# A change to a kernel

A Trainium2 kernel in raw Bass. Each change is traced through the code before it is run; then its result is given, and at the end why.

## The inputs

From the reference program:

~~~python
kernel_name = 'mk_prb_d1_jaxref_r4_e74d09'
~~~

The reference program's inputs, by name, type and shape:

~~~text
L0_attn_x: float32 [4, 2048, 256]
L0_attn_Wq: float32 [256, 256]
L0_attn_bq: float32 [256]
L0_attn_Wk: float32 [256, 256]
L0_attn_bk: float32 [256]
L0_attn_Wv: float32 [256, 256]
L0_attn_bv: float32 [256]
L0_attn_Wo: float32 [256, 256]
L0_attn_bo: float32 [256]
L0_ffn_k0: bool [512, 1024]
L0_ffn_k1: bool [1024, 1024]
L0_ffn_k2: bool [1024, 256]
L0_ffn_s0: float32 []
L0_ffn_s1: float32 []
L0_ffn_s2: float32 []
~~~

## The kernel

This version passes the check below. Parts that the changes do not touch are left out, as marked.

~~~python
from contextlib import ExitStack
import numpy as np
import concourse.bass as bass
from concourse import mybir
ALU = mybir.AluOpType
ACT = mybir.ActivationFunctionType
AX = mybir.AxisListType
F32 = mybir.dt.float32
F32R = mybir.dt.float32r
BF16 = mybir.dt.bfloat16
U8 = mybir.dt.uint8
I32 = mybir.dt.int32
P = 128
B, N, D, H = 4, 2048, 256, 16
DH = D // H
T = B * N
G = B * H
F = 1024
C = 512
NC = T // C
CB = N // C
TT = C // P
DT = D // P
FT = F // P
KT = N // P
PARTS = 2
AUG = 3 * DH
ROWS = AUG + PARTS
EPS = 1e-5
ADDED = 2
SCALE = 1.0 / float(np.sqrt(np.float32(D)))
SAFE = 40.0
THETA = 10000.0
HEADS = 4
PASSES = G // HEADS
STEPS = HEADS * KT
PBUF = 4
BANKS = 3
FFN_FROM = 2
PIECES = 4
ACT_TURN = 25
SPLIT_AT = 44
SUMS = 2 * FT
GROUPS = SUMS + TT
def turns(with_projection):
    tasks = [(n, m, 1.0) for n in range(FT) for m in range(2 * DT)]
    if with_projection:
        tasks += [(GROUPS + t, m, 2.0) for t in range(TT) for m in range(DT)]
    tasks += [(FT + n, m, 1.0) for n in range(FT) for m in range(2 * FT)]
    tasks += [(SUMS + t, m, 0.5) for t in range(TT) for m in range(2 * FT)]
    size = {n: max(m for k, m, _ in tasks if k == n) + 1 for n, _, _ in tasks}
    rate = sum(cost for _, _, cost in tasks) / STEPS
    by_step, ends, spent, at = [], [], 0.0, 0
    for s in range(STEPS + FFN_FROM):
        turn = []
        while at < len(tasks) and (spent < rate * (s + 1 - FFN_FROM) - 1e-6 or s == STEPS + FFN_FROM - 1):
            turn.append(tasks[at][:2])
            spent += tasks[at][2]
            at += 1
        by_step.append(turn)
        ends.append([n for n, m in turn if m == size[n] - 1])
    order = [n for end in ends for n in end]
    return by_step, ends, {n: k for k, n in enumerate(order)}
TURNS, ENDS, ORDER = zip(*(turns(p) for p in (False, True)))
def groups_before(i, projects):
    return (GROUPS + TT) * i - CB * TT if projects else GROUPS * i
def ahead(b, r, n):
    return (b, r + n) if r + n < CB else (b + 1, r + n - CB)
def exists(last_batch, r, n):
    return not last_batch or r + n < CB
def prepare(nc, a, w, scratch):
    ctx = ExitStack()
    with ctx:
        def sb(name, shape, dt):
            return ctx.enter_context(nc.sbuf_tensor(name, shape, dt))
        def sem(name):
            return ctx.enter_context(nc.semaphore(name))
        x_chunk = sb("x_chunk", [P, 2, TT, D], F32)
        stats = sb("stats", [P, 2, TT, 6], F32)
        mean2 = sb("mean2", [P, 2, TT], F32)
        diff = sb("diff", [P, 2, TT], F32)
        var = sb("var", [P, 2, TT], F32)
        eps = sb("eps", [P, 1], F32)
        minus_one = sb("minus_one", [P, 1], F32)
        std = sb("std", [P, 2, TT], F32)
        rstd = sb("rstd", [P, 2, TT], F32)
        shift_ln = sb("shift_ln", [P, 2, TT], F32)
        xn = sb("xn", [P, 2, TT, D], F32)
# ... lines 89 to 105 left out
        k0 = sb("k0", [P, 2 * DT, F], U8)
        k1 = sb("k1", [P, FT, F], U8)
        k2 = sb("k2", [P, FT, D], U8)
        d0 = sb("d0", [P, DT, F], BF16)
        s_in = sb("s_in", [P, 3], F32)
        sign = sb("sign", [P, 3], F32)
        size = sb("size", [P, 3], F32)
        sign2 = sb("sign2", [P, 3], F32)
        sign_n = sb("sign_n", [P, 3], F32)
# ... lines 115 to 124 left out
        ps_t = ctx.enter_context(nc.psum_tensor("ps_t", [P, DT, C], F32))
        ps_p = ctx.enter_context(nc.psum_tensor("ps_p", [P, 2, C], F32))
        ps_v = ctx.enter_context(nc.psum_tensor("ps_v", [P, TT, D], F32))
        ps_n = ctx.enter_context(nc.psum_tensor("ps_n", [P, 2, C], F32))
# ... lines 129 to 178 left out
        def _(sp):
            sp.dma_start(ident[:], a["ident"]).then_inc(ident_loaded, 16)
            for n, name in enumerate(("Wq", "Wk")):
                sp.dma_start(wqk[:, n], a[name].rearrange("(k p) n -> p k n", p=P)).then_inc(weights_loaded, 16)
            for n, name in enumerate(("bq", "bk")):
                sp.dma_start(bqk[:, n], a[name].rearrange("(m p) -> p m", p=P), allow_slow_non_contiguous=True).then_inc(weights_loaded, 16)
            sp.dma_start(per_head_f[:], a["per_head"]).then_inc(weights_loaded, 16)
            sp.dma_start(wv[:], a["Wv"].rearrange("(k p) n -> p k n", p=P)).then_inc(weights_loaded, 16)
            sp.dma_start(cos[:], a["cos"]).then_inc(tables_loaded, 16)
            sp.dma_start(sin[:], a["sin"]).then_inc(tables_loaded, 16)
            for n, name in enumerate(("s0", "s1", "s2")):
                sp.dma_start(s_in[:, n:n + 1], a[name].broadcast_to([P, 1])).then_inc(ffn_loaded, 16)
            sp.dma_start(k0[:], a["k0"].rearrange("(k p) n -> p k n", p=P)).then_inc(ffn_loaded, 16)
# ... lines 192 to 200 left out
            with sp.Fori(0, B) as b:
                for r in range(CB):
# ... lines 203 to 205 left out
                    for j in range(4):
# ... lines 207 to 210 left out
                        sp.wait_ge(parts_ready, 16 * b + (4 * r + j + 3))
                        sp.dma_start((q_out if j < DT else k_out)[b, j % DT, r], parts[:, j % 2].bitcast(F32)).then_inc(parts_stored[j % 2], 16)
            sp.wait_ge(fill_ready, 2)
            sp.dma_start(scratch["shift"][0], fill[:].bitcast(F32)).then_inc(fill_stored, 16)
# ... lines 215 to 223 left out
            def deviation(n, u):
                act.wait_ge(var_ready, n + 1)
                nc.scalar.activation(std[:, u], var[:, u], ACT.Sqrt, bias=eps[:, 0:1], scale=1.0 / D).then_inc(std_ready, 1)
            def normalise(b, r):
                u = r % 2
                act.wait_ge(ln_ready, 4 * b + (r + 1))
                act.wait_ge(xn_used, 4 * b + (r + 1))
                for t in range(TT):
                    last = nc.scalar.activation(xn[:, u, t], x_chunk[:, u, t], ACT.Identity,
                                                bias=shift_ln[:, u, t:t + 1], scale=rstd[:, u, t:t + 1])
                last.then_inc(xn_ready, 1)
            def load_x(b, r, then):
                u = r % 2
                act.wait_ge(xn_ready, 4 * b + (r + 1))
                act.dma_start(x_chunk[:, u], x_c[then[0], then[1]]).then_inc(chunk_loaded[u], 16)
            def transposed(b, r):
                u = r % 2
                act.wait_ge(xn_used, 4 * b + (r + 3))
                act.wait_ge(xnT_stored[u], 32 * b + 16 * (r // 2 + 1))
                nc.scalar.activation(xnT[:, u].rearrange("p k n -> p (k n)"), ps_t[:].rearrange("p k n -> p (k n)"),
                                     ACT.Copy).then_inc(xnT_ready, 1)
# ... lines 245 to 290 left out
        def _(pe):
            def turn(b, r):
                u = r % 2
                pe.wait_ge(xn_ready, 4 * b + (r + 1))
                for t in range(TT):
                    for k in range(DT):
                        last = nc.tensor.transpose(ps_t[:, k, t * P:(t + 1) * P], xn[:, u, t, k * P:(k + 1) * P], ident[:])
                last.then_inc(xn_used, 1)
# ... lines 299 to 329 left out
            pe.wait_ge(worst_ready, 1)
            nc.tensor.transpose(ps_t[0:1, 0, 0:P], worst[:], ident[:]).then_inc(worst_turned, 1)
            pe.wait_ge(bound_ready, 1)
            nc.tensor.matmul(ps_t[0:G, 1, 0:1], ones[:], bound[:], start=True, stop=True).then_inc(bound_spread, 1)
        @block.gpsimd
        def _(pool):
            pool.wait_ge(tables_loaded, 32)
            pool.sem_inc(turn_done, 8)
            with pool.Fori(0, B) as b:
                for r in range(CB):
                    for j in range(4):
# ... lines 341 to 343 left out
                        if j == ADDED + 1:
                            pool.wait_ge(turn_done, 16 * b + (n + 7))
                        nc.gpsimd.tensor_tensor(by_cos[:, j % 2], qk[:, n % 8], cos[:, at], ALU.mult).then_inc(turn_step, 1)
                        pool.wait_ge(swap_done, 16 * b + (n + 1))
                        nc.gpsimd.tensor_tensor(swapped[:, j % 2], swapped[:, j % 2], sin[:, at], ALU.mult).then_inc(turn_step, 1)
                        if j == ADDED:
                            continue
# ... lines 351 to 356 left out
        def _(dve):
            steps = [0]
            def done(ins, on=None):
                steps[0] += 1
                ins.then_inc(bound_step, 1)
                dve.wait_ge(bound_step, steps[0])
# ... lines 363 to 386 left out
            def factors(bb, rr):
                u, n = rr % 2, 4 * bb + rr
                dve.wait_ge(std_ready, n + 1)
                nc.vector.reciprocal(rstd[:, u], std[:, u]).then_inc(rstd_done, 1)
                dve.wait_ge(rstd_done, n + 1)
                nc.vector.scalar_tensor_tensor(out=shift_ln[:, u], in0=mean2[:, u], scalar=-0.5, in1=rstd[:, u],
                                               op0=ALU.mult, op1=ALU.mult).then_inc(ln_ready, 1)
# ... lines 394 to 396 left out
            nc.vector.tensor_copy(per_head[:], per_head_f[:]).then_inc(consts_ready, 1)
            def swap(b, n):
                dve.wait_ge(qk_ready, 16 * b + (n + 1))
                dve.wait_ge(turn_done, 16 * b + (n + 7))
                dve.sem_inc(swap_begun, 1)
                nc.vector.stream_shuffle(swapped[:, n % 2], qk[:, n % 8], [i ^ 1 for i in range(32)]).then_inc(swap_done, 1)
            def keep_norms(b, r):
                dve.wait_ge(norm_done, 4 * b + (r + 2))
                dve.wait_ge(norm_used, 4 * b + (r + 2))
                nc.vector.tensor_tensor(norms[:], norms[:], ps_n[:, r % 2], ALU.max).then_inc(norm_used, 1)
            def split(b, n):
                x, p = turned[:, n % 2], parts[:, n % 2]
                if n % 4 == ADDED:
                    dve.wait_ge(turn_done, 16 * b + (n + 8))
                    dve.wait_ge(turn_step, 32 * b + (2 * n + 2))
                    dve.wait_ge(parts_ready, 16 * b + (n + 1))
                    nc.vector.tensor_tensor(x, by_cos[:, n % 2], swapped[:, n % 2], ALU.add).then_inc(turn_done, 1)
                dve.wait_ge(turn_done, 16 * b + (n + 9))
                dve.wait_ge(parts_stored[n % 2], 128 * b + 16 * (n // 2 + 1))
                nc.vector.tensor_copy(p[:, 0], x).then_inc(split_step, 1)
                dve.wait_ge(split_step, 16 * b + (n + 1))
                nc.vector.tensor_tensor(p[:, 1], x, p[:, 0].bitcast(F32), ALU.subtract).then_inc(parts_ready, 1)
            def bound_scores():
                dve.wait_ge(worst_turned, 1)
                done(nc.vector.tensor_copy(worst_row[:], ps_t[0:1, 0, 0:P]))
                done(nc.vector.tensor_tensor(prod[:], worst_row[:, 0:P // 2], worst_row[:, P // 2:P], ALU.mult))
                nc.vector.tensor_reduce(bound2[:], prod[:], AX.X, ALU.max).then_inc(bound2_ready, 1)
                dve.wait_ge(bound2_ready, 1)
                nc.vector.tensor_scalar(w["loose"][:], bound2[:], (SAFE / SCALE) ** 2, 0.0, ALU.is_le, ALU.is_equal).then_inc(fill_ready, 1)
            def spread_bound():
                dve.wait_ge(bound_spread, 1)
                done(nc.vector.tensor_scalar(bcol[:], ps_t[0:G, 1, 0:1], -1.0, None, ALU.mult))
                nc.vector.tensor_scalar(fill[:], zero[:].bitcast(F32), bcol[:, 0:1], None, ALU.add).then_inc(fill_ready, 1)
            def batch(b, last_batch):
                for r in range(CB):
# ... lines 432 to 439 left out
                    if exists(last_batch, r, 2):
                        factors(*ahead(b, r, 2))
                    if not another:
                        keep_norms(b, r)
                        dve.wait_ge(norm_used, NC + 2)
                        nc.vector.tensor_reduce(worst[:], norms[:], AX.X, ALU.max).then_inc(worst_ready, 1)
                        split(b, n + 2)
                        bound_scores()
                    else:
                        split(b, n + 2)
                    if another:
                        keep_norms(b, r)
                        swap(b, n + 4)
                    split(b, n + 3)
                    if another:
                        swap(b, n + 5)
                    else:
                        spread_bound()
            sums(0, 1)
            swap(0, 0)
            factors(0, 1)
            swap(0, 1)
            dve.wait_ge(ffn_loaded, 16 * 6)
            nc.vector.tensor_tensor(d0[:], k0[:, 0:DT], k0[:, DT:2 * DT], ALU.subtract).then_inc(d0_ready, 1)
            done(nc.vector.tensor_scalar(sign2[:], s_in[:], 0.0, 2.0, ALU.is_ge, ALU.mult))
            done(nc.vector.tensor_scalar(sign[:], sign2[:], -1.0, None, ALU.add))
            done(nc.vector.tensor_tensor(size[:], s_in[:], sign[:], ALU.mult))
            done(nc.vector.tensor_scalar(sign2[:], sign[:], 2.0, None, ALU.mult))
            done(nc.vector.tensor_scalar(scale01[:], size[:, 0:1], size[:, 1:2], 8.0, ALU.mult, ALU.mult))
            done(nc.vector.tensor_tensor(w["scale"][:], scale01[:], s_in[:, 2:3], ALU.mult))
            nc.vector.tensor_scalar(sign_n[:], sign[:], -1.0, None, ALU.mult).then_inc(signs_ready, 1)
            with dve.Fori(0, B - 1) as b:
                batch(b, False)
            batch(B - 1, True)
def maxima(nc, w, scratch):
    ctx = ExitStack()
    with ctx:
        def sb(name, shape, dt):
            return ctx.enter_context(nc.sbuf_tensor(name, shape, dt))
        def sem(name):
            return ctx.enter_context(nc.semaphore(name))
# ... lines 481 to 484 left out
        ps = ctx.enter_context(nc.psum_tensor("ps_max", [P, 2, N], F32))
# ... lines 486 to 494 left out
        def _(sp):
            loose = sp.value_load(w["loose"][0:1, 0:1], min_val=0, max_val=1)
            with sp.If(loose > 0):
                with sp.Fori(0, G) as g:
# ... lines 499 to 505 left out
                    for n in range(PARTS):
                        sp.dma_start(shift_out[g, n], parts[:, n].bitcast(F32), allow_slow_non_contiguous=True).then_inc(shift_stored, 16)
                sp.wait_ge(shift_stored, 16 * PARTS * (G + 1))
        @block.tensor
        def _(pe):
            loose = pe.value_load(w["loose"][0:1, 0:1], min_val=0, max_val=1)
            with pe.If(loose > 0):
                pe.sem_inc(scores_ready, KT)
                with pe.Fori(0, G) as g:
                    pe.wait_ge(rows_loaded, 16 * 4 * g + 16 * 4)
                    for t in range(KT):
                        pe.wait_ge(scores_used, KT * g + (t + 1))
                        for c in range(CB):
                            last = nc.tensor.matmul(ps[:, t % 2, c * C:(c + 1) * C], q_rows[:, t * P:(t + 1) * P],
                                                    k_rows[:, c * C:(c + 1) * C], start=True, stop=True)
                        last.then_inc(scores_ready, 1)
                pe.wait_ge(scores_used, KT * G + 2)
        @block.vector
        def _(dve):
            loose = dve.value_load(w["loose"][0:1, 0:1], min_val=0, max_val=1)
            with dve.If(loose > 0):
                dve.sem_inc(scores_used, 2)
                dve.sem_inc(shift_stored, 16 * PARTS)
                with dve.Fori(0, G) as g:
                    for t in range(KT):
                        dve.wait_ge(scores_ready, KT * g + (KT + t + 1))
                        nc.vector.tensor_reduce(least[:, t:t + 1], ps[:, t % 2], AX.X, ALU.max, negate=True).then_inc(scores_used, 1)
                    dve.wait_ge(scores_used, KT * g + (KT + 2))
                    dve.wait_ge(shift_stored, 16 * PARTS * g + 16 * PARTS)
# ... lines 535 to 537 left out
GROUP_ROWS = P // 2
LOADS = 2 * (2 + 4)
def heads_of(scratch):
    return (scratch[name].rearrange("a (g d) n -> g a d n", d=DH) for name in ("k", "q"))
def load_rows(sp, scratch, g, q_rows, k_rows, loaded):
    k_head, q_head = heads_of(scratch)
    shift = scratch["shift"].rearrange("a g (h w n) -> g w a h n", w=2, n=C)
    q_half = scratch["q"].rearrange("a (g d) (h w n) -> g a w d h n", d=DH, w=2, n=C)
    for w in range(2):
        at = GROUP_ROWS * w
        sp.dma_start(k_rows[at:at + 2 * DH, :].bitcast(F32), k_head[g]).then_inc(loaded, 16)
        sp.dma_start(k_rows[at + 2 * DH:at + AUG, :].bitcast(F32), k_head[g, 0]).then_inc(loaded, 16)
        sp.dma_start(q_rows[at:at + DH].bitcast(F32), q_half[g, 0, w]).then_inc(loaded, 16)
        sp.dma_start(q_rows[at + DH:at + 2 * DH].bitcast(F32), q_half[g, 0, w]).then_inc(loaded, 16)
        sp.dma_start(q_rows[at + 2 * DH:at + AUG].bitcast(F32), q_half[g, 1, w]).then_inc(loaded, 16)
        sp.dma_start(q_rows[at + AUG:at + ROWS].bitcast(F32), shift[g, w]).then_inc(loaded, 16)
def attend(nc, a, w, scratch, out):
    ctx = ExitStack()
    with ctx:
        def sb(name, shape, dt):
            return ctx.enter_context(nc.sbuf_tensor(name, shape, dt))
        def sem(name):
            return ctx.enter_context(nc.semaphore(name))
# ... lines 561 to 565 left out
        sums = sb("sums", [P, 2, C], F32)
        xT = sb("xT", [P, DT, C], F32)
        xT_hi = sb("xT_hi", [P, DT, C], F32R)
        xT_lo = sb("xT_lo", [P, DT, C], F32R)
        h1_hi = sb("h1_hi", [P, FT, C], F32R)
        h1_lo = sb("h1_lo", [P, FT, C], F32R)
        h2_hi = sb("h2_hi", [P, FT, C], F32R)
        h2_lo = sb("h2_lo", [P, FT, C], F32R)
        rest = sb("rest_sum", [P, TT, D], F32)
        bo = sb("bo", [P, D], F32)
        wo = sb("wo", [P, DT, D], F32)
        bv = sb("bv", [P, DT], F32)
        headsT = sb("headsT", [P, DT, C], F32)
        y = sb("y", [P, TT, D], F32)
        bv_wide = y[:, 0].rearrange("p (k n) -> p k n", k=DT)
        last_headsT = probs[:, :, 0:DT * C].rearrange("p r (k n) -> p r k n", k=DT)
        last_y = probs[:, :, DT * C:DT * C + TT * D].rearrange("p r (t d) -> p r t d", t=TT)
        ps_s = ctx.enter_context(nc.psum_tensor("ps_s", [P, 2, 2, C], F32))
        ps_o = ctx.enter_context(nc.psum_tensor("ps_o", [P, C], F32))
        ps_f = ctx.enter_context(nc.psum_tensor("ps_f", [P, BANKS, C], F32))
        rows_loaded = [sem(f"rows_loaded{u}") for u in range(2)]
        v_loaded = [sem(f"v_loaded{u}") for u in range(2)]
        consts_loaded = sem("out_consts_loaded")
        xT_loaded = sem("xT_loaded")
        x_loaded = sem("x_loaded")
        y_loaded = sem("y_loaded")
        last_loaded = [sem(f"last_loaded{r}") for r in range(CB)]
        bv_spread = sem("bv_spread")
        bias_made = sem("bias_made")
        bias_ready = sem("bias_ready")
        rows_set = sem("rows_set")
        ones_set = sem("ones_set")
        turn_begun = sem("turn_begun")
        scores_ready = sem("scores_ready")
        probs_ready = sem("probs_ready")
        pv_done = sem("pv_done")
        raw_ready = sem("raw_ready")
        tail_begun = sem("tail_begun")
        sums_spread = sem("sums_spread")
        sums_inverted = sem("sums_inverted")
        heads_ready = sem("heads_ready")
        heads_stored = [sem(f"heads_stored{u}") for u in range(2)]
        xT_high = sem("xT_high")
        xT_split = sem("xT_split")
        group_done = sem("group_done")
        high_ready = sem("high_ready")
        group_used = sem("group_used")
        rest_ready = sem("rest_ready")
        rest_stored = sem("rest_stored")
        y_stored = sem("y_stored")
        last_done = sem("last_done")
        last_ready = sem("last_ready")
        v_src = scratch["v"]
        out_rows = scratch["heads"].rearrange("(g d) n -> g d n", d=DH)
        xT_src = scratch["xnT"].rearrange("(b r) (k p) n -> b r p k n", r=CB, p=P)
        x_src = a["x"].rearrange("b (r t p) d -> b r p t d", p=P, t=TT)
        rest_out = scratch["rest"].rearrange("(b r t p) d -> b r p t d", b=B, p=P, t=TT)
        heads_src = scratch["heads"].rearrange("(b k p) (r n) -> b r p k n", b=B, p=P, n=C)
        y_out = out.rearrange("b (r t p) d -> b r p t d", p=P, t=TT)
        block = ctx.enter_context(nc.Block())
        @block.sync
        def _(sp):
            def load_head(g, u):
                load_rows(sp, scratch, g, q_rows[:, u], k_rows[:, u], rows_loaded[u])
            def load_v(g, u):
                sp.dma_start(v_ones[:, u, :, 0:DH], v_src[g]).then_inc(v_loaded[u], 16)
            def store_head(i, j):
                u = j % 2
                sp.wait_ge(heads_ready, HEADS * i + (j + 1))
                for c in range(CB):
                    sp.dma_start(out_rows[HEADS * i + j, :, c * C:(c + 1) * C], heads[32 * c:32 * c + DH, u]).then_inc(heads_stored[u], 16)
            def one_pass(b, r, last):
                i = CB * b + r
                projects = not (type(b) is int and b == 0)
                sp.wait_ge(rest_stored, 16 * i + 16)
                sp.sem_inc(turn_begun, 1)
                sp.dma_start(rest[:], x_src[b, r]).then_inc(x_loaded, 16)
                if projects:
                    for u in range(2):
                        sp.wait_ge(heads_stored[u], 2 * 16 * CB * CB * b + 16 * CB)
                        sp.sem_inc(turn_begun, 1)
                    sp.wait_ge(y_stored, 16 * i - 16 * (CB - 1))
                    sp.sem_inc(turn_begun, 1)
                    sp.dma_start(headsT[:], heads_src[b - 1, r]).then_inc(y_loaded, 16)
                    sp.dma_start(y[:], rest_out[b - 1, r]).then_inc(y_loaded, 16)
                for j in range(HEADS):
                    u = j % 2
                    if not last or j < 2:
                        sp.wait_ge(scores_ready, 2 * STEPS * i + 2 * KT * (j + 1))
                        load_head(HEADS * i + (j + 2), u)
                        sp.wait_ge(pv_done, STEPS * i + (KT * (j + 1) + PBUF))
                        sp.sem_inc(turn_begun, 1)
                        load_v(HEADS * i + (j + 2), u)
                    if j == 1 and not last:
                        sp.wait_ge(xT_split, i + 1)
                        sp.sem_inc(turn_begun, 1)
                        sp.dma_start(xT[:], xT_src[b, r + 1] if r < CB - 1 else xT_src[b + 1, 0]).then_inc(xT_loaded, 16)
                    if j == 2 and projects:
                        sp.wait_ge(group_used, groups_before(i, True) + (ORDER[True][GROUPS + TT - 1] + 1 + BANKS))
                        sp.sem_inc(turn_begun, 1)
                        sp.dma_start(y_out[b - 1, r], y[:]).then_inc(y_stored, 16)
                    if j >= 1:
                        store_head(i, j - 1)
                sp.wait_ge(group_used, groups_before(i, projects) + (len(ORDER[projects]) + BANKS))
                sp.sem_inc(turn_begun, 1)
                sp.dma_start(rest_out[b, r], rest[:]).then_inc(rest_stored, 16)
                store_head(i, HEADS - 1)
            sp.wait_ge(rows_set, 1)
            load_head(0, 0)
            sp.dma_start(bo[:], a["bo"].rearrange("(o n) -> o n", o=1).broadcast_to([P, D])).then_inc(consts_loaded, 16)
            sp.dma_start(bv[:], a["bv"].rearrange("(k p) -> p k", p=P), allow_slow_non_contiguous=True).then_inc(consts_loaded, 16)
            sp.dma_start(wo[:], a["Wo"].rearrange("(k p) n -> p k n", p=P)).then_inc(consts_loaded, 16)
            load_v(0, 0)
            sp.dma_start(xT[:], xT_src[0, 0]).then_inc(xT_loaded, 16)
# ... lines 680 to 685 left out
            for r in range(CB):
                one_pass(0, r, False)
            with sp.Fori(1, B - 1) as b:
                for r in range(CB):
                    one_pass(b, r, False)
            for r in range(CB):
                one_pass(B - 1, r, r == CB - 1)
# ... lines 693 to 703 left out
        def _(act):
            def exponentials(i, s):
                for half in range(2):
                    act.wait_ge(scores_ready, 2 * STEPS * i + (2 * s + half + 1))
                    if half == 0:
                        act.wait_ge(pv_done, STEPS * i + (s + 1))
                    nc.scalar.activation(probs[:, s % PBUF, half * 2 * C:(half + 1) * 2 * C],
                                         ps_s[:, half].rearrange("p c n -> p (c n)"), ACT.Exp, scale=SCALE).then_inc(probs_ready, 1)
            for s in range(ACT_TURN):
                exponentials(0, s)
            with act.Fori(0, PASSES - 1) as i:
                for s in range(ACT_TURN, STEPS + ACT_TURN):
                    exponentials(i, s)
            for s in range(ACT_TURN, STEPS):
                exponentials(PASSES - 1, s)
        @block.tensor
        def _(pe):
            def scores(i, s, half):
                j, t = s // KT, s % KT
                u = j % 2
                if t == 0 and half == 0:
                    pe.wait_ge(rows_loaded[u], 16 * LOADS * 2 * i + 16 * LOADS * (j // 2 + 1))
                pe.wait_ge(probs_ready, 2 * STEPS * i + (2 * s + half + 1))
                for w in range(2):
                    rows = slice(GROUP_ROWS * w, GROUP_ROWS * w + ROWS)
                    last = nc.tensor.matmul(ps_s[:, half, w], k_rows[rows, u, t * P:(t + 1) * P],
                                            q_rows[rows, u, half], start=True, stop=True)
                last.then_inc(scores_ready, 1)
            def weigh(i, s):
                j, t = s // KT, s % KT
                u = j % 2
                if t == 0 and s == 0:
                    pe.wait_ge(ones_set, 1)
                if t == 0:
                    pe.wait_ge(v_loaded[u], 32 * i + 16 * (j // 2 + 1))
                    pe.wait_ge(raw_ready, HEADS * i + (j + 2))
                pe.wait_ge(probs_ready, 2 * STEPS * i + (2 * s + 4))
                for c in range(CB):
                    last = nc.tensor.matmul(ps_o[32 * c:32 * c + 2 * DH], v_ones[:, u, t], probs[:, s % PBUF, c * C:(c + 1) * C],
                                            start=(t == 0), stop=(t == KT - 1))
                last.then_inc(pv_done, 1)
            def beside(i, projects, n, m):
                k_th = ORDER[projects][n]
                before = groups_before(i, projects)
                bank = k_th % BANKS
                if m == 0:
                    pe.wait_ge(group_used, before + (k_th + 2 if k_th < BANKS - 1 else k_th + 1))
                    if n == 0:
                        pe.wait_ge(xT_split, i + 1)
                    if n == FT or n == SUMS:
                        pe.wait_ge(group_used, before + (ORDER[projects][n - 2] + 1 + BANKS))
                    if n == GROUPS:
                        pe.wait_ge(y_loaded, 32 * i - 32 * (CB - 1))
                if m == 2 * (FT - 1) and (n == FT or n == SUMS):
                    pe.wait_ge(group_used, before + (ORDER[projects][n - 1] + 1 + BANKS))
                if n < FT:
                    k, x, wt = m // 2, (xT_hi, xT_lo)[m % 2], w["w0"]
                    to, lhs, rhs, size = ps_f[:, bank], wt[:, k, n * P:(n + 1) * P], x[:, k], 2 * DT
                elif n < SUMS:
                    k, x, wt = m // 2, (h1_hi, h1_lo)[m % 2], w["w1"]
                    to, lhs, rhs, size = ps_f[:, bank], wt[:, k, (n - FT) * P:(n - FT + 1) * P], x[:, k], 2 * FT
                elif n < GROUPS:
                    k, x, t = m // 2, (h2_hi, h2_lo)[m % 2], n - SUMS
                    to, lhs, rhs, size = ps_f[:, bank, 0:D], x[:, k, t * P:(t + 1) * P], w["w2"][:, k], 2 * FT
                else:
                    t = n - GROUPS
                    to, lhs, rhs, size = ps_f[:, bank, 0:D], headsT[:, m, t * P:(t + 1) * P], wo[:, m], DT
                last = nc.tensor.matmul(to, lhs, rhs, start=(m == 0), stop=(m == size - 1))
                if m == size - 1:
                    last.then_inc(group_done, 1)
            def one_pass(i, projects, last=False):
                for s in range(FFN_FROM, STEPS + FFN_FROM, 2):
                    ahead_of = s < STEPS or not last
                    if ahead_of:
                        scores(i, s, 0)
                        scores(i, s, 1)
                    for n, m in TURNS[projects][s]:
                        beside(i, projects, n, m)
                    if ahead_of:
                        scores(i, s + 1, 0)
                    for n, m in TURNS[projects][s + 1]:
                        beside(i, projects, n, m)
                    if ahead_of:
                        scores(i, s + 1, 1)
                    weigh(i, s - 2)
                    weigh(i, s - 1)
            pe.sem_inc(pv_done, PBUF)
            for s in range(FFN_FROM):
                for half in range(2):
                    scores(0, s, half)
            pe.wait_ge(consts_loaded, 48)
            pe.wait_ge(bv_spread, 1)
            for k in range(DT):
                last = nc.tensor.matmul(ps_f[:, 0, 0:D], bv_wide[:, k], wo[:, k], start=(k == 0), stop=(k == DT - 1))
            last.then_inc(bias_made, 1)
            with pe.Fori(0, CB) as i:
                one_pass(i, False)
            with pe.Fori(CB, PASSES - 1) as i:
                one_pass(i, True)
            one_pass(PASSES - 1, True, last=True)
            pe.wait_ge(group_used, groups_before(PASSES, True) + BANKS)
            pe.wait_ge(raw_ready, G + 2)
            for r in range(CB):
                pe.wait_ge(last_loaded[r], 32)
                for t in range(TT):
                    if r > 0:
                        pe.wait_ge(last_ready, TT * (r - 1) + t + 1)
                    bank = (ps_f[:, t] if t < BANKS else ps_o)[:, 0:D]
                    for k in range(DT):
                        last = nc.tensor.matmul(bank, last_headsT[:, r, k, t * P:(t + 1) * P], wo[:, k], start=(k == 0), stop=(k == DT - 1))
                    last.then_inc(last_done, 1)
        @block.gpsimd
        def _(pool):
            nc.gpsimd.memset(v_ones[:, :, :, DH:2 * DH], 1.0).then_inc(ones_set, 1)
            pool.sem_inc(probs_ready, 2)
            pool.wait_ge(bias_ready, 1)
            def one_pass(i):
                for j in range(HEADS):
                    u = j % 2
                    if j == 0:
                        pool.wait_ge(x_loaded, 16 * i + 16)
                        for t in range(TT):
                            add = nc.gpsimd.tensor_tensor(rest[:, t], rest[:, t], bo[:], ALU.add)
                        add.then_inc(rest_ready, 1)
                    pool.wait_ge(sums_inverted, PIECES * HEADS * i + PIECES * (j + 1))
                    nc.gpsimd.tensor_tensor(heads[:, u], heads[:, u], sums[:, u], ALU.mult).then_inc(heads_ready, 1)
            with pool.Fori(0, PASSES) as i:
                one_pass(i)
        @block.vector
        def _(dve):
            def finish(i, j):
                u = j % 2
                dve.wait_ge(heads_stored[u], 32 * CB * i + 16 * CB * (j // 2 + 1))
                dve.wait_ge(pv_done, STEPS * i + (KT * (j + 1) + PBUF))
                nc.vector.tensor_copy(heads[:, u], ps_o[:]).then_inc(raw_ready, 1)
                dve.wait_ge(raw_ready, HEADS * i + (j + 3))
                dve.sem_inc(tail_begun, 1)
                nc.vector.stream_shuffle(sums[:, u], heads[:, u], [DH] * 32).then_inc(sums_spread, 1)
            def invert(i, j, piece):
                at = sums[:, j % 2, piece * (C // PIECES):(piece + 1) * (C // PIECES)]
                dve.wait_ge(sums_spread, HEADS * i + (j + 1))
                nc.vector.reciprocal(at, at).then_inc(sums_inverted, 1)
            def take(i, projects, n):
                k_th = ORDER[projects][n]
                bank = k_th % BANKS
                dve.wait_ge(group_done, groups_before(i, projects) + (k_th + 1))
                if n < SUMS:
                    hi, lo = ((h1_hi, h1_lo), (h2_hi, h2_lo))[n // FT]
                    hi, lo = hi[:, n % FT], lo[:, n % FT]
                    nc.vector.tensor_scalar(hi, ps_f[:, bank], 0.0, None, ALU.max).then_inc(high_ready, 1)
                    dve.wait_ge(high_ready, SUMS * i + (n + 1))
                    nc.vector.scalar_tensor_tensor(out=lo, in0=ps_f[:, bank], scalar=0.0, in1=hi.bitcast(F32),
                                                   op0=ALU.max, op1=ALU.subtract).then_inc(group_used, 1)
                elif n < GROUPS:
                    t = n - SUMS
                    if t == 0:
                        dve.wait_ge(rest_ready, i + 1)
                    nc.vector.scalar_tensor_tensor(out=rest[:, t], in0=ps_f[:, bank, 0:D], scalar=w["scale"][:, 0:1], in1=rest[:, t],
                                                   op0=ALU.mult, op1=ALU.add).then_inc(group_used, 1)
                else:
                    t = n - GROUPS
                    if t == 0:
                        dve.wait_ge(y_loaded, 32 * i - 32 * (CB - 1))
                    nc.vector.tensor_tensor(y[:, t], ps_f[:, bank, 0:D], y[:, t], ALU.add).then_inc(group_used, 1)
            def split(i):
                dve.wait_ge(xT_loaded, 16 * i + 16)
                nc.vector.tensor_copy(xT_hi[:], xT[:]).then_inc(xT_high, 1)
                dve.wait_ge(xT_high, i + 1)
                nc.vector.tensor_tensor(xT_lo[:], xT[:], xT_hi[:].bitcast(F32), ALU.subtract).then_inc(xT_split, 1)
            def one_pass(i, projects, last=False):
                for s in range(FFN_FROM, STEPS + FFN_FROM, 2):
                    for n in ENDS[projects][s] + ENDS[projects][s + 1]:
                        take(i, projects, n)
                    if s % KT == 0:
                        finish(i, s // KT - 1)
                    if s > KT and s % KT // 2 in range(1, PIECES + 1):
                        invert(i, s // KT - 1, s % KT // 2 - 1)
                    if s == SPLIT_AT and not last:
                        split(i + 1)
                for piece in range(PIECES):
                    invert(i, HEADS - 1, piece)
            nc.vector.memset(k_rows[:].bitcast(F32), 1.0).then_inc(rows_set, 1)
            dve.sem_inc(raw_ready, 2)
            dve.wait_ge(consts_loaded, 48)
            for k in range(DT):
                last = nc.vector.tensor_copy(bv_wide[:, k], bv[:, k:k + 1].broadcast_to([P, P]))
            last.then_inc(bv_spread, 1)
            split(0)
            dve.wait_ge(bias_made, 1)
            nc.vector.tensor_tensor(bo[:], bo[:], ps_f[:, 0, 0:D], ALU.add).then_inc(bias_ready, 1)
            dve.wait_ge(bias_ready, 1)
            dve.sem_inc(group_used, BANKS)
            with dve.Fori(0, CB) as i:
                one_pass(i, False)
            with dve.Fori(CB, PASSES - 1) as i:
                one_pass(i, True)
            one_pass(PASSES - 1, True, last=True)
            for r in range(CB):
                for t in range(TT):
                    bank = (ps_f[:, t] if t < BANKS else ps_o)[:, 0:D]
                    dve.wait_ge(last_done, TT * r + t + 1)
                    nc.vector.tensor_tensor(last_y[:, r, t], bank, last_y[:, r, t], ALU.add).then_inc(last_ready, 1)
def layer(nc, a, out):
    def dram(name, shape, dt):
        return nc.dram_tensor(name, shape, dt, kind="Internal").ap()
# ... lines 909 to 917 left out
    with ExitStack() as ctx:
        w = {
            "w0": ctx.enter_context(nc.sbuf_tensor("ffn_w0", [P, DT, F], F32R)),
            "w1": ctx.enter_context(nc.sbuf_tensor("ffn_w1", [P, FT, F], F32R)),
            "w2": ctx.enter_context(nc.sbuf_tensor("ffn_w2", [P, FT, D], F32R)),
            "scale": ctx.enter_context(nc.sbuf_tensor("ffn_scale", [P, 1], F32)),
            "loose": ctx.enter_context(nc.sbuf_tensor("loose", [1, 1], I32)),
# ... lines 925 to 928 left out
def tables():
    inv = np.float32(1.0) / np.float32(THETA) ** (np.arange(0, DH, 2, dtype=np.float32) / np.float32(DH))
    angle = np.arange(N, dtype=np.float32)[None, :] * np.repeat(inv.astype(np.float32), 2)[:, None]
    sign = np.where(np.arange(DH) % 2 == 0, np.float32(-1), np.float32(1))[:, None]
    cos = np.tile(np.cos(angle), (P // DH, 1)).astype(np.float32)
    sin = np.tile(np.sin(angle) * sign, (P // DH, 1)).astype(np.float32)
    same = (np.arange(P)[:, None] // DH == np.arange(32)[None, :] // (32 * DH // P)).astype(np.float32)
    return {"cos": cos, "sin": sin, "ident": np.eye(P, dtype=np.float32), "per_head": same}
INPUTS = {"x": "L0_attn_x", "Wq": "L0_attn_Wq", "bq": "L0_attn_bq", "Wk": "L0_attn_Wk", "bk": "L0_attn_bk", "Wv": "L0_attn_Wv",
          "bv": "L0_attn_bv", "Wo": "L0_attn_Wo", "bo": "L0_attn_bo", "k0": "L0_ffn_k0", "k1": "L0_ffn_k1", "k2": "L0_ffn_k2",
          "s0": "L0_ffn_s0", "s1": "L0_ffn_s1", "s2": "L0_ffn_s2"}
def kernel(**inputs):
    import concourse.bacc as bacc
    from concourse.bass_utils import run_bass_kernel_spmd
    nc = bacc.Bacc("TRN2", target_bir_lowering=False, num_devices=1)
    arrays, args = {}, {}
    for name, given in INPUTS.items():
# ... lines 946 to 951 left out
    for name, x in arrays.items():
        args[name[3:]] = nc.dram_tensor(name, x.shape, mybir.dt.from_np(x.dtype), kind="ExternalInput").ap()
    out = nc.dram_tensor("out_y", (B, N, D), F32, kind="ExternalOutput").ap()
    layer(nc, args, out)
    r = run_bass_kernel_spmd(nc, [arrays], core_ids=[0])
    return r.results[0]["out_y"]
~~~

## The check

Each version is built for the chip and then run in the instruction-level simulator with its race detector on. The run must end, and the outputs must be finite and agree with the reference within bounds. A version can fail by a data race, a semaphore race, a deadlock, NaN or inf, wrong values, a read of memory that it has not written, or a refusal by the build. The simulator fills memory that was never written with NaN and refuses most reads of bytes that still belong to an earlier tile. The race detector takes semaphore waits and drains, with what follows from them, as order. Queue order serves between TensorE's matmuls and transposes, except in the row-tile case below; on another engine it does not order a compute instruction's write after an earlier compute instruction's read, whatever the distance. It also counts as data races, when nothing orders them, two engines on one PSUM bank and 32-partition quadrant, reads included; two matmuls from different row tiles of one tiling mode into one bank and quadrant; and two Pool instructions in which different Q7 cores both read or both write the same 16 partitions, the cores being counted from each operand's start partition. A wait on an engine's compute instruction covers its earlier compute instructions. Most reads of SBUF or PSUM bytes last written under another tensor's name are refused, padding included.

## Change 1, to the kernel above

~~~diff
--- before.py
+++ after.py
@@ -42,26 +42,29 @@
 SPLIT_AT = 44
 SUMS = 2 * FT
 GROUPS = SUMS + TT
-def turns(with_projection):
-    tasks = [(n, m, 1.0) for n in range(FT) for m in range(2 * DT)]
-    if with_projection:
-        tasks += [(GROUPS + t, m, 2.0) for t in range(TT) for m in range(DT)]
-    tasks += [(FT + n, m, 1.0) for n in range(FT) for m in range(2 * FT)]
-    tasks += [(SUMS + t, m, 0.5) for t in range(TT) for m in range(2 * FT)]
-    size = {n: max(m for k, m, _ in tasks if k == n) + 1 for n, _, _ in tasks}
-    rate = sum(cost for _, _, cost in tasks) / STEPS
-    by_step, ends, spent, at = [], [], 0.0, 0
-    for s in range(STEPS + FFN_FROM):
-        turn = []
-        while at < len(tasks) and (spent < rate * (s + 1 - FFN_FROM) - 1e-6 or s == STEPS + FFN_FROM - 1):
-            turn.append(tasks[at][:2])
-            spent += tasks[at][2]
-            at += 1
-        by_step.append(turn)
-        ends.append([n for n, m in turn if m == size[n] - 1])
-    order = [n for end in ends for n in end]
-    return by_step, ends, {n: k for k, n in enumerate(order)}
-TURNS, ENDS, ORDER = zip(*(turns(p) for p in (False, True)))
+SWAPS = FT + TT // 2
+FIRST, PROJECT, SECOND, THIRD = range(4)
+def pairs(layer):
+    return {FIRST: FT // 2, PROJECT: TT // 2, SECOND: FT // 2, THIRD: TT // 2}[layer]
+def number(layer, pair, side):
+    return {FIRST: 0, PROJECT: GROUPS, SECOND: FT, THIRD: SUMS}[layer] + 2 * pair + side
+VISITS = {FIRST: [4, 4], PROJECT: [4, 0], SECOND: [4, 2, 4, 3, 3, 3, 4, 2, 4, 3], THIRD: [7, 4, 5, 5, 7, 4]}
+def cycles(with_projection):
+    visits, ends, order = [], [], []
+    for layer in (FIRST, PROJECT, SECOND, THIRD):
+        for pair in range(pairs(layer)):
+            at = 0
+            for count in VISITS[layer]:
+                present = layer != PROJECT or with_projection
+                visits.append([(layer, pair, at + m) for m in range(count)] if present else [])
+                at += count
+            ends += [[] for _ in VISITS[layer][::2]]
+            if layer != PROJECT or with_projection:
+                ends[-1] = [number(layer, pair, side) for side in range(2)]
+                order += ends[-1]
+    assert len(ends) == STEPS // 2
+    return visits, ends, {n: k for k, n in enumerate(order)}
+TURNS, ENDS, ORDER = zip(*(cycles(p) for p in (False, True)))
 def groups_before(i, projects):
     return (GROUPS + TT) * i - CB * TT if projects else GROUPS * i
 def ahead(b, r, n):
@@ -607,6 +610,7 @@
         heads_stored = [sem(f"heads_stored{u}") for u in range(2)]
         xT_high = sem("xT_high")
         xT_split = sem("xT_split")
+        half_done = sem("half_done")
         group_done = sem("group_done")
         high_ready = sem("high_ready")
         group_used = sem("group_used")
@@ -742,55 +746,71 @@
                     last = nc.tensor.matmul(ps_o[32 * c:32 * c + 2 * DH], v_ones[:, u, t], probs[:, s % PBUF, c * C:(c + 1) * C],
                                             start=(t == 0), stop=(t == KT - 1))
                 last.then_inc(pv_done, 1)
-            def beside(i, projects, n, m):
-                k_th = ORDER[projects][n]
+            def beside(i, projects, layer, pair, m):
+                first = ORDER[projects][number(layer, pair, 0)]
                 before = groups_before(i, projects)
-                bank = k_th % BANKS
+                banks = (first % BANKS, (first + 1) % BANKS)
                 if m == 0:
-                    pe.wait_ge(group_used, before + (k_th + 2 if k_th < BANKS - 1 else k_th + 1))
-                    if n == 0:
+                    pe.wait_ge(group_used, before + (first + 3 if first == 0 else first + 2))
+                    if layer == FIRST and pair == 0:
                         pe.wait_ge(xT_split, i + 1)
-                    if n == FT or n == SUMS:
-                        pe.wait_ge(group_used, before + (ORDER[projects][n - 2] + 1 + BANKS))
-                    if n == GROUPS:
+                    if layer == PROJECT and pair == 0:
                         pe.wait_ge(y_loaded, 32 * i - 32 * (CB - 1))
-                if m == 2 * (FT - 1) and (n == FT or n == SUMS):
-                    pe.wait_ge(group_used, before + (ORDER[projects][n - 1] + 1 + BANKS))
-                if n < FT:
-                    k, x, wt = m // 2, (xT_hi, xT_lo)[m % 2], w["w0"]
-                    to, lhs, rhs, size = ps_f[:, bank], wt[:, k, n * P:(n + 1) * P], x[:, k], 2 * DT
-                elif n < SUMS:
-                    k, x, wt = m // 2, (h1_hi, h1_lo)[m % 2], w["w1"]
-                    to, lhs, rhs, size = ps_f[:, bank], wt[:, k, (n - FT) * P:(n - FT + 1) * P], x[:, k], 2 * FT
-                elif n < GROUPS:
-                    k, x, t = m // 2, (h2_hi, h2_lo)[m % 2], n - SUMS
-                    to, lhs, rhs, size = ps_f[:, bank, 0:D], x[:, k, t * P:(t + 1) * P], w["w2"][:, k], 2 * FT
-                else:
-                    t = n - GROUPS
-                    to, lhs, rhs, size = ps_f[:, bank, 0:D], headsT[:, m, t * P:(t + 1) * P], wo[:, m], DT
-                last = nc.tensor.matmul(to, lhs, rhs, start=(m == 0), stop=(m == size - 1))
-                if m == size - 1:
-                    last.then_inc(group_done, 1)
+                if pair == 0 and layer in (SECOND, THIRD) and m in (0, 2 * (FT - 2)):
+                    sums_of = (FIRST, SECOND)[layer == THIRD]
+                    needed = FT // 2 - 1 if m else FT // 2 - 2
+                    pe.wait_ge(group_used, before + (ORDER[projects][number(sums_of, needed, 1)] + 1 + BANKS))
+                if layer == PROJECT:
+                    side, k = m // DT, m % DT
+                    t = 2 * pair + side
+                    last = nc.tensor.matmul(ps_f[:, banks[side], 0:D], headsT[:, k, t * P:(t + 1) * P], wo[:, k],
+                                            start=(k == 0), stop=(k == DT - 1))
+                    if k == DT - 1:
+                        last.then_inc(group_done, 1)
+                    return
+                size = 2 * (DT if layer == FIRST else FT)
+                phase, part = m // size, m % size
+                k, low = part // 2, part % 2
+                swap = SWAPS * i + pair + {FIRST: 0, SECOND: FT // 2, THIRD: FT}[layer] + 1
+                if m == size:
+                    pe.wait_ge(half_done, 2 * swap)
+                for w in range(2):
+                    side = (w + phase) % 2
+                    rows = slice(GROUP_ROWS * w, GROUP_ROWS * (w + 1))
+                    n = 2 * pair + side
+                    if layer == FIRST:
+                        to, lhs, rhs = ps_f[:, banks[side]], w0[rows, k, n * P:(n + 1) * P], (xT_hi, xT_lo)[low][rows, k]
+                    elif layer == SECOND:
+                        to, lhs, rhs = ps_f[:, banks[side]], w1[rows, k, n * P:(n + 1) * P], (h1_hi, h1_lo)[low][rows, k]
+                    else:
+                        to, lhs, rhs = ps_f[:, banks[side], 0:D], (h2_hi, h2_lo)[low][rows, k, n * P:(n + 1) * P], w2[rows, k]
+                    last = nc.tensor.matmul(to, lhs, rhs, start=(m == 0), stop=(m == 2 * size - 1))
+                    if m == size - 1:
+                        last.then_inc(half_done, 1)
+                    if m == 2 * size - 1:
+                        last.then_inc(group_done, 1)
             def one_pass(i, projects, last=False):
-                for s in range(FFN_FROM, STEPS + FFN_FROM, 2):
-                    ahead_of = s < STEPS or not last
-                    if ahead_of:
+                for c in range(STEPS // 2):
+                    s = FFN_FROM + 2 * c
+                    more = s < STEPS or not last
+                    if more:
                         scores(i, s, 0)
                         scores(i, s, 1)
-                    for n, m in TURNS[projects][s]:
-                        beside(i, projects, n, m)
-                    if ahead_of:
+                    for layer, pair, m in TURNS[projects][2 * c]:
+                        beside(i, projects, layer, pair, m)
+                    if more:
                         scores(i, s + 1, 0)
-                    for n, m in TURNS[projects][s + 1]:
-                        beside(i, projects, n, m)
-                    if ahead_of:
+                    for layer, pair, m in TURNS[projects][2 * c + 1]:
+                        beside(i, projects, layer, pair, m)
+                    if more:
                         scores(i, s + 1, 1)
                     weigh(i, s - 2)
                     weigh(i, s - 1)
+            w0, w1, w2 = w["w0"], w["w1"], w["w2"]
             pe.sem_inc(pv_done, PBUF)
             for s in range(FFN_FROM):
-                for half in range(2):
-                    scores(0, s, half)
+                scores(0, s, 0)
+                scores(0, s, 1)
             pe.wait_ge(consts_loaded, 48)
             pe.wait_ge(bv_spread, 1)
             for k in range(DT):
@@ -846,7 +866,7 @@
             def take(i, projects, n):
                 k_th = ORDER[projects][n]
                 bank = k_th % BANKS
-                dve.wait_ge(group_done, groups_before(i, projects) + (k_th + 1))
+                dve.wait_ge(group_done, groups_before(i, projects) + (k_th + 1 if n >= GROUPS else k_th + 2 - k_th % 2))
                 if n < SUMS:
                     hi, lo = ((h1_hi, h1_lo), (h2_hi, h2_lo))[n // FT]
                     hi, lo = hi[:, n % FT], lo[:, n % FT]
@@ -871,8 +891,9 @@
                 dve.wait_ge(xT_high, i + 1)
                 nc.vector.tensor_tensor(xT_lo[:], xT[:], xT_hi[:].bitcast(F32), ALU.subtract).then_inc(xT_split, 1)
             def one_pass(i, projects, last=False):
-                for s in range(FFN_FROM, STEPS + FFN_FROM, 2):
-                    for n in ENDS[projects][s] + ENDS[projects][s + 1]:
+                for c in range(STEPS // 2):
+                    s = FFN_FROM + 2 * c
+                    for n in ENDS[projects][c]:
                         take(i, projects, n)
                     if s % KT == 0:
                         finish(i, s // KT - 1)
~~~

### Trace

1. The diff, hunk by hunk.
- Hunk 1: `turns` becomes `cycles`. Groups go in pairs, with `VISITS`, `number` and `SWAPS = 10`. `TURNS` has 64 visits and `ENDS` has 32 cycles.
- Hunk 2: new semaphore `half_done`.
- Hunk 3: `beside` uses two `ps_f` banks per pair and 64-row matmuls (`rows` 0:64 and 64:128) that swap banks at `m == size`. It has new `group_used` and `half_done` waits. `one_pass` is indexed by `c`, and `w0, w1, w2` are bound.
- Hunk 4: `take` waits on `group_done` with a new count.
- Hunk 5: the DVE `one_pass` is indexed by `c`.

2. Schedule counts. DT=2, FT=8, TT=4, STEPS=64.
- Cycles: FIRST 4×1, PROJECT 2×1, SECOND 4×5, THIRD 2×3, total 32, so the assert holds. Visits: 8+4+40+12 = 64.
- m per pair: FIRST 8 = 2·4, SECOND 32 = 2·16, THIRD 32, PROJECT 4.
- ORDER without projection is 0..19. With projection: FIRST 0–7, PROJECT 8–11, SECOND 12–19, THIRD 20–23. `first` is always even.
- `w0..w2` are bound before the first `one_pass` call, and they are the same tensors as before.

3. Arithmetic. Phase 0 sends rows 0:64 to side 0 and rows 64:128 to side 1. Phase 1 swaps them, so each bank receives both halves for every k and `low`. `start=(m == 0)` fires once per bank, on different banks. `lhs` and `rhs` both start at partition 0 or both at 64, like the `scores` operands. The sums are complete.

4. Bank reuse at `m == 0`. `group_used` starts at BANKS=3, so the value `before+3+k` means k takes of this pass are done.
- Pair `first` overwrites the banks of groups first−3 and first−2, so it needs first−1 takes, the value `before+first+2`. That matches the wait.
- first=2: banks 2 and 0, wait before+4, take 0 done.
- first=0: before+3, all takes of the previous pass. This covers the bank renumbering (20 or 24 groups).
- These takes each follow a wait on `group_done`, so earlier PE writes to those banks are complete.
- The bank DVE may still read, (first−1)%3, is neither first%3 nor (first+1)%3. No conflict arises here.

5. Does the swap of row tiles collide? The Trainium skill, "PSUM — Partial Sum Buffer", says different row tiles must not write one bank at the same time and that software has to order them.
- Inside a phase, each bank has one row tile.
- At `m == size`, `pe.wait_ge(half_done, 2 * swap)` applies. Both matmuls of `m == size-1` increment, so each pair adds 2.
- i=0: FIRST swaps 1–4, SECOND 5–8, THIRD 9–10. i=1 begins at 11 and waits for 22. i=15 ends at swap 160, value 320.
- PROJECT returns before this code, so the count does not depend on `projects`.
- Each wait equals the full count at that point and covers all of phase 0. Increments and waiter are on one engine in order, so the value is unambiguous.

6. `group_done` and `take`. Non-project pairs add 2 at `m == 2*size-1`.
- k_th even waits for k_th+2, and k_th odd waits for k_th+1, so both wait for the full pair.
- `groups_before` is even (20i or 24i−16).
- PROJECT groups increment one at a time at full 128 rows, and the take waits for k_th+1. Side 1 writes another bank while DVE reads side 0.

7. Inputs of the later layers.
- SECOND pair 0, m=0: `needed=2`, `number(FIRST,2,1)=5`, wait before+9, takes 0–5 done, `h1` k=0..5.
- m=12: `needed=3`, wait before+11, takes 0–7 done. Part 12 is k=6, the first use of it.
- THIRD without projection: `number(SECOND,2,1)=13`, wait before+17. Then 15 gives before+19, matching k=6 and k=7.
- Overwriting `h1` in the next pass follows a `group_done` that covers all earlier SECOND reads. `h2` and `xT_hi` are handled in step 9.

8. Can the new placement deadlock? DVE cycle c runs the takes, then `finish` when s%16==0 (c=7, 15, 23, 31), which needs `pv_done` from `weigh(s-1)` in PE cycle c. PE `weigh(s-2)` at c=8 needs `raw_ready` from the finish at c=7.
- PE waits on `group_used` in cycle c need only takes from cycles up to c−1. The FIRST pair in cycle 1 needs take 0 from cycle 0. SECOND pair 0 in cycle 6 needs before+14 with projection, take 10 from cycle 5. The m=12 wait needs cycle 3.
- THIRD pair 0 starts in cycle 26. Its m=12 falls in the third visit (11–15, cycle 27) and needs the take from cycle 25.
- `finish` waits on `heads_stored`. At j=2, SP waits for `group_used` through take 23 (PROJECT, cycle 5) before `store_head(i,1)`, which is met early.
- At the end of a pass SP waits for all takes (cycle 31), then stores `rest` and head 3. The next pass's `x_loaded` and `y_loaded` need only that and earlier stores. PE needs `y_loaded` in cycle 4.
- Meanwhile `load_head` for j=0 needs `scores_ready` 32, reached near cycle 6, and comes after those loads on SP.
- `rest_ready` is needed in DVE cycle 28. Pool gives it at j=0 after `x_loaded`.
- No cycle of waits closes.

9. Write after read on moved schedules.
- `split(i+1)` at s=44 (c=21) overwrites `xT_hi` and `xT_lo`. FIRST reads ended in cycle 3, covered by DVE's `group_done` waits.
- A `take` writing `h2` in pass i+1 waited on a `group_done` later than the THIRD reads of pass i.
- `headsT` reload for pass i+1: SP has waited for all `group_used` of pass i, which follow PE's PROJECT reads.
- The `y` store waits on ORDER[True][23]=11, value before+15, the last PROJECT take.
- DVE's earlier read of `h1_hi` as `in1` against its rewrite: PE's wait on `group_used` at first=0 leads to `group_done`, which orders them.

10. Neighbours on PE.
- The bias matmul into `ps_f[:,0]` is read by DVE before `sem_inc(group_used, BANKS)`, and the first pair waits for 3.
- `scores` uses 50 rows at 0 and 64, in `ps_s` banks distinct from `ps_f`. Their reuse is guarded by `probs_ready` as before.
- The tail waits for `groups_before(16,True)+3 = 371`, which is 3+4·20+12·24.
- For float32r matmuls on a 64-row tile at partition 64, `k_rows` is accessed through `.bitcast(F32)`, which suggests `scores` already runs that form. Its declaration is left out, and the Trainium skill does not say more.
- Lines 680–685 and 693–703 are left out and are not judged.

11. Weighing. The riskiest new access is the phase-1 matmul from the other row tile into a bank still accumulating. `pe.wait_ge(half_done, 2 * swap)` closes it, with exact counts. Next is bank reuse across pairs, closed by the `first + 2` wait through the takes. Sums, counts and wait order hold. The remaining risk is a builder or detector rule on half-row accumulation into one bank. The version is expected to pass.

Verdict before the run: it passes the check (chance of passing: 80 in 100).

### Result

The version passed the check. It also gave the right result on a Trainium2 chip.

## Why change 1 passed

A near version failed with a data race:

~~~text
PsumBankConflict: PSUM bank conflict (core 0): PE WRITE(ps_f) and the earlier PE WRITE(ps_f) both use PSUM bank 6, partitions 0-31, and nothing orders them: the earlier instruction is PE instruction #472 and engine PE is only synchronized with PE instructions through #462. PSUM collision: two Tensor Engine matmuls from different row tiles (stationary operands at SBUF partitions 64 and 0, tiling mode 64x128) write the same PSUM bank quadrant (partitions 0-127 and 0-127) without ordering. The PE array runs different row tiles of one tiling mode concurrently; on trn2 this is NRT error 1004 (PSUM_COLLISION) at 4 or more fp32 columns per matmul and silently wrong sums at 1-2 columns.
[cut]
~~~

From that version to this one:

~~~diff
--- before.py
+++ after.py
@@ -43,4 +43,5 @@
 SUMS = 2 * FT
 GROUPS = SUMS + TT
+SWAPS = FT + TT // 2
 FIRST, PROJECT, SECOND, THIRD = range(4)
 def pairs(layer):
@@ -610,4 +611,5 @@
         xT_high = sem("xT_high")
         xT_split = sem("xT_split")
+        half_done = sem("half_done")
         group_done = sem("group_done")
         high_ready = sem("high_ready")
@@ -770,4 +772,7 @@
                 phase, part = m // size, m % size
                 k, low = part // 2, part % 2
+                swap = SWAPS * i + pair + {FIRST: 0, SECOND: FT // 2, THIRD: FT}[layer] + 1
+                if m == size:
+                    pe.wait_ge(half_done, 2 * swap)
                 for w in range(2):
                     side = (w + phase) % 2
@@ -781,4 +786,6 @@
                         to, lhs, rhs = ps_f[:, banks[side], 0:D], (h2_hi, h2_lo)[low][rows, k, n * P:(n + 1) * P], w2[rows, k]
                     last = nc.tensor.matmul(to, lhs, rhs, start=(m == 0), stop=(m == 2 * size - 1))
+                    if m == size - 1:
+                        last.then_inc(half_done, 1)
                     if m == 2 * size - 1:
                         last.then_inc(group_done, 1)
~~~

The change splits each feed-forward matmul into two 64-row halves (`rows` at partition 0 and at 64). In phase 0 each `ps_f` bank of a pair gets one half. At `m == size`, `side = (w + phase) % 2` swaps them, so the bank just written from one row tile is next written from the other. Queue order on TensorE does not serve across row tiles of one tiling mode in one bank and quadrant. The check says so, and the Trainium skill, "PSUM — Partial Sum Buffer", says that software must order such writes.

`pe.wait_ge(half_done, 2 * swap)` supplies that order. Both matmuls of `m == size - 1` increment `half_done`, so each non-projecting pair adds 2. With `SWAPS = 10`, the wait is always the full count (2 first, 320 last).

The near version lacks these lines. Its message names two PE writes to `ps_f` in bank 6, stationary operands at partitions 64 and 0, with PE synchronized only through #462 and the earlier write at #472. The message does not say which `m` they are. The waits on `group_used` order a bank between pairs, so the swap is the only point left where a `ps_f` bank changes row tile without a wait. It gives error 1004 on trn2 for such a pair; no chip run of the near version is shown. In the kernel before the change these matmuls used all 128 rows, so queue order sufficed.

The trace in hindsight. The forecast was right. Step 5 decided it: it found the row-tile swap and counted `half_done` exactly.

Step 8 is loose, not false, in "needs `scores_ready` 32, reached near cycle 6". Four increments precede the loop and each cycle adds four, giving 32 at the end of cycle 6 in pass 0. The wait is `2 * STEPS * i + 2 * KT * (j + 1)`, so "32" holds for pass 0 only; later passes need 128·i + 32, which is also reached at the end of cycle 6, so the conclusion stands.

Step 10 rested on the left-out declaration of `k_rows`. The pass and the chip run settle that doubt, and step 11's doubt about half-row accumulation into one bank.

To carry over. When a change makes matmuls from different row tiles accumulate into one PSUM bank, find each point where the bank passes from one row tile to the other. For row tiles of one tiling mode in one bank and quadrant, check that TensorE waits there on a semaphore whose count covers the last write of the other tile, or that an explicit drain of TensorE stands there.
